# A change to a kernel

A Trainium2 kernel in raw Bass. Each change is traced through the code before it is run; then its result is given, and at the end why.

## The inputs

The reference program's inputs, by name, type and shape:

~~~text
x: float32 [8, 256, 256]
ctx_1024: float32 [8, 77, 256]
fside_BxS2_0: float32 [8, 77]
mask_BxS2_bk0: bool [8, 77]
g_xattn: float32 [4]
g_ffn: float32 [4]
L0_xattn_Wq: float32 [256, 256]
L0_xattn_bq: float32 [256]
L0_xattn_Wk: float32 [256, 256]
L0_xattn_bk: float32 [256]
L0_xattn_Wv: float32 [256, 256]
L0_xattn_bv: float32 [256]
L0_ffn_gate_w: float32 [8, 256]
L0_ffn_gate_bias: float32 [8]
L0_ffn_w1: float32 [8, 256, 256]
L0_ffn_w3: float32 [8, 256, 256]
L0_ffn_w2: float32 [8, 256, 256]
L0_ffn_sw1: float32 [512, 256]
L0_ffn_sw3: float32 [512, 256]
L0_ffn_sw2: float32 [256, 512]
L1_xattn_Wq: float32 [256, 256]
L1_xattn_Wk: float32 [256, 256]
L1_xattn_Wv: float32 [256, 256]
L1_xattn_Wo: float32 [256, 256]
L1_ffn_centroids: float32 [8, 256]
L1_ffn_ln_g: float32 [8, 256]
L1_ffn_ln_b: float32 [8, 256]
L1_ffn_w1: float32 [8, 256, 1024]
L1_ffn_b1: float32 [8, 1024]
L1_ffn_w2: float32 [8, 1024, 256]
L1_ffn_b2: float32 [8, 256]
L2_xattn_ln_x_g: float32 [256]
L2_xattn_ln_x_b: float32 [256]
L2_xattn_ln_l_g: float32 [256]
L2_xattn_ln_l_b: float32 [256]
L2_xattn_q_gamma: float32 [64]
L2_xattn_k_gamma: float32 [64]
L2_xattn_W_q: float32 [256, 256]
L2_xattn_W_kv: float32 [256, 512]
L2_xattn_W_out: float32 [256, 256]
L2_xattn_b_out: float32 [256]
L2_ffn_Ws1: float32 [256, 128]
L2_ffn_Ws2: float32 [128, 256]
L2_ffn_W1: float32 [8, 256, 128]
L2_ffn_W2: float32 [8, 128, 256]
L2_ffn_Wr: float32 [256, 8]
L3_xattn_Wq: float32 [256, 256]
L3_xattn_bq: float32 [256]
L3_xattn_Wkv: float32 [256, 512]
L3_xattn_bkv: float32 [512]
L3_xattn_Wp: float32 [256, 256]
L3_xattn_bp: float32 [256]
L3_ffn_Wg: float32 [256, 8]
L3_ffn_bg: float32 [8]
L3_ffn_We: float32 [8, 256, 256]
L3_ffn_be: float32 [8, 256]
~~~

## The kernel

This version passes the check below. Parts that the changes do not touch are left out, as marked.

~~~python
from contextlib import ExitStack
import concourse.bass as bass
import numpy as np
from concourse import mybir
F32 = mybir.dt.float32
BF16 = mybir.dt.bfloat16
I32 = mybir.dt.int32
U8 = mybir.dt.uint8
ALU = mybir.AluOpType
ACT = mybir.ActivationFunctionType
AX_X = mybir.AxisListType.X
P = 128
BATCH, SEQ, DIM = 8, 256, 256
TOKENS = BATCH * SEQ
TILES = TOKENS // P
TPB = SEQ // P
KD = DIM // P
KEYS = 77
CTX = BATCH * KEYS
EXPERTS = 8
LN_EPS = 1e-5
ROOM = 4608
def wait(eng, sem, value):
    if isinstance(value, int) and value <= 0:
        return
    eng.wait_ge(sem, value)
# ... lines 27 to 29 left out
def steps(eng, n, body):
    body(0)
    with eng.Fori(1, n - 1) as i:
        body(i)
    body(n - 1)
# ... lines 35 to 46 left out
def nth(ap, i):
    if isinstance(i, int):
        return ap[:, i, :]
    return ap[:, bass.ds(i, 1), :].rearrange("p a d -> p (a d)")
def span(i, width):
    return slice(i * width, (i + 1) * width) if isinstance(i, int) else bass.ds(i * width, width)
class Chip:
# ... lines 54 to 57 left out
        self.xnT = sb("xnT", [P, KD, TOKENS], F32)
        self.ident = sb("ident", [P, P], F32)
        self.gate = sb("gate", [P, 8], F32)
        self.powers = sb("powers", [P, 4], F32)
        self.keep = sb("keep", [P, TILES, DIM], F32)
        self.bank = ctx.enter_context(nc.psum_tensor("bank", [P, 8, 512], F32))
        self.ctxT = sb("ctxT", [P, KD, CTX], F32)
        self.room = sb("room", [P, ROOM], F32)
# ... lines 66 to 73 left out
    def sb(self, name, shape, dt):
        return self.ctx.enter_context(self.nc.sbuf_tensor(name, shape, dt))
class Logits:
    def __init__(self, chip):
        self.chip, self.taken = chip, 0
# ... lines 79 to 87 left out
        for _ in range(n):
# ... lines 89 to 95 left out
class Stage:
    def __init__(self, chip, name, ctx):
        self.chip, self.nc, self.name, self.ctx = chip, chip.nc, name, ctx
    def sb(self, name, shape, dt=F32):
        return self.ctx.enter_context(self.nc.sbuf_tensor(f"{self.name}_{name}", shape, dt))
    def sem(self, name):
        semaphore = self.nc.alloc_semaphore(name=f"{self.name}_{name}")
        self.chip.finished.append(semaphore)
        return semaphore
# ... lines 105 to 107 left out
        self.areas, self.used = areas, [0] * len(areas)
# ... lines 109 to 162 left out
        self.chip, self.banks, self.depth = st.chip, banks, depth
        self.keep, self.keep_again, self.affine, self.share = keep, keep_again, affine, share
        self.xn = st.sb("xn", [P, depth, DIM])
        self.x_updated = st.sem("x_updated")
# ... lines 167 to 177 left out
        before = t - self.depth + 1
# ... lines 179 to 192 left out
    def gpsimd(self, pool, t, u, n=1):
        self.main.power(pool, t, u, n)
        if self.twice is not None:
            self.twice.power(pool, t, u, n)
    def tensor(self, pe, t, u):
        pe.wait_ge(self.main.normed, t + 1)
        wait(pe, self.copied, t - len(self.banks) + 1)
        for k in range(KD):
            last = pe.transpose(self.banks[u % len(self.banks)][:, k * P:(k + 1) * P], self.xn[:, u, k * P:(k + 1) * P],
                                self.chip.ident[:, :])
        last.then_inc(self.transposed, 1)
# ... lines 204 to 208 left out
        bank = self.banks[u % len(self.banks)]
# ... lines 210 to 220 left out
        self.norm, self.per = norm, norm.depth // 2
        self.groups = TILES // self.per
    def group(self, g):
        return [(t, t % self.norm.depth) for t in range(self.per * g, self.per * g + self.per)]
    def vector(self, dve, before=lambda g: None):
# ... lines 226 to 232 left out
    def gpsimd(self, pool):
        for g in range(self.groups):
            self.norm.gpsimd(pool, *self.group(g)[0], self.per)
    def tensor(self, pe, tiles=range(TILES)):
        for t in tiles:
            self.norm.tensor(pe, t, t % self.norm.depth)
    def scalar(self, act, tiles=range(TILES)):
        for t in tiles:
            self.norm.scalar(act, t, t % self.norm.depth)
class Loads:
    def __init__(self, chip, name):
        self.chip, self.at, self.copies = chip, 0, []
        self.loaded = chip.nc.alloc_semaphore(name=f"{name}_loaded")
    def place(self, dram, *shape, parts=P):
        n = int(np.prod(shape))
        room = self.chip.room[0:parts, self.at:self.at + n]
# ... lines 249 to 260 left out
        for room, dram in self.copies:
            sp.dma_start(room, dram).then_inc(self.loaded, 16)
    def tensor_keys(self, pe):
        pass
    def tensor_values(self, pe):
        pass
    def scalar_keys(self, act):
        pass
    def vector_values(self, dve):
        pass
# ... lines 271 to 275 left out
        slots = scratch.rows.rearrange("(p r) d -> p (r d)", p=P)
        size = slots.shape[1] // parts
        self.slots = slots[:, part * size:(part + 1) * size]
        self.strips, self.width = strips, size // strips
# ... lines 280 to 294 left out
        norm = NextNorm(st, [chip.bank[:, n, :] for n in (6, 7)], depth=8)
        tiles = AllTiles(norm)
        per = tiles.per
# ... lines 298 to 304 left out
        block = ctx.enter_context(nc.Block())
# ... lines 306 to 326 left out
        def _(pool):
            pool.wait_ge(powers_ready, 4)
            pool.wait_ge(small_loaded, 48)
            tiles.gpsimd(pool)
        @block.tensor
        def _(pe):
            pe.wait_ge(small_loaded, 48)
            tiles.tensor(pe, halves[0])
            pe.wait_ge(context_loaded, 16)
            ahead.tensor_keys(pe)
            tiles.tensor(pe, halves[1])
            ahead.tensor_values(pe)
        @block.scalar
        def _(act):
            act.wait_ge(small_loaded, 48)
            act.activation(chip.gate[:, :], raw_gate[:, :], ACT.Tanh).then_inc(gate_ready, 1)
            tiles.scalar(act, halves[0])
            ahead.scalar_keys(act)
            tiles.scalar(act, halves[1])
# ... lines 346 to 356 left out
        self.kT_projected, self.kT_ready = st.sem("kT_projected"), st.sem("kT_ready")
        self.v_projected, self.v_ready = st.sem("v_projected"), st.sem("v_ready")
        self.groups = [(m, h) for m in range(KD) for h in range(2)]
# ... lines 360 to 362 left out
    def tensor_keys(self, pe):
        self.ready(pe)
        for m, h in self.groups:
            for k in range(KD):
                last = pe.matmul(self.k_bank[2 * m + h][:, 0:self.HALF], self.w["Wk"][:, k, m * P:(m + 1) * P],
                                 self.chip.ctxT[:, k, h * self.HALF:(h + 1) * self.HALF], start=(k == 0), stop=(k == KD - 1))
            last.then_inc(self.kT_projected, 1)
    def tensor_values(self, pe):
        for b in range(BATCH):
            wait(pe, self.v_ready, b - 1)
            for k in range(KD):
                last = pe.matmul(self.v_bank[b % 2][0:KEYS, 0:DIM], self.chip.ctxT[:, k, b * KEYS:(b + 1) * KEYS],
                                 self.w["Wv"][:, k, :], start=(k == 0), stop=(k == KD - 1))
            last.then_inc(self.v_projected, 1)
    def scalar_keys(self, act):
        self.ready(act)
        for m, h in self.groups:
            act.wait_ge(self.kT_projected, 2 * m + h + 1)
            act.activation(self.kT[:, m, h * self.HALF:(h + 1) * self.HALF], self.k_bank[2 * m + h][:, 0:self.HALF],
                           ACT.Identity, bias=self.bias["bk"][:, m:m + 1]).then_inc(self.kT_ready, 1)
    def vector_values(self, dve):
        self.ready(dve)
        for b in range(BATCH):
            dve.wait_ge(self.v_projected, b + 1)
            dve.tensor_tensor(self.v[:, b, :], self.v_bank[b % 2][0:KEYS, 0:DIM], self.bv[:, :],
                              ALU.add).then_inc(self.v_ready, 1)
# ... lines 389 to 392 left out
        bank = chip.bank
# ... lines 394 to 397 left out
        norm = NextNorm(st, [bank[:, 7, :]], keep=chip.keep)
# ... lines 399 to 417 left out
        block = ctx.enter_context(nc.Block())
        @block.sync
        def _(sp):
            def chunk(i, u):
                feed.sync(sp, i, u)
                clearing.sync(sp, 2 * i + u)
            pairs(sp, feed.chunks, chunk)
            clearing.finish(sp)
# ... lines 426 to 544 left out
        def _(pool):
            def batch(b, ahead):
                for u in range(TPB):
                    norm.gpsimd(pool, TPB * b + u, u)
                for u in range(2):
                    feed.low(pool, b, u)
            batches(pool, batch)
# ... lines 552 to 556 left out
class HeadsAhead(Loads):
    HALF = CTX // 2
    def __init__(self, chip, a, layer):
        super().__init__(chip, f"l{layer}x")
        pre = f"L{layer}_xattn_"
        self.layer, self.key_bias = layer, layer == 1
        self.values_ahead = layer == 3
        self.w = {n: self.weights(a[pre + n]) for n in ("Wk", "Wv", "Wq", "Wo")}
        self.head_of = self.place(a["head_of"], CHUNK_HEADS)
        if self.key_bias:
            self.bias = self.place(a["key_bias"].partition_broadcast(P), CTX)
# ... lines 568 to 573 left out
        if self.key_bias:
            self.bias_rows = self.place(None, CTX // 2).bitcast(BF16)
# ... lines 576 to 582 stand in the diff
        self.kT_projected, self.kT_ready = sem("kT_projected"), sem("kT_ready")
        self.q0_projected, self.q0_ready = sem("q0_projected"), sem("q0_ready")
        self.v_projected, self.v_ready = sem("v_projected"), sem("v_ready")
        self.bias_ready = sem("bias_ready")
    def sem(self, name):
        semaphore = self.chip.nc.alloc_semaphore(name=f"heads{self.layer}_{name}")
        self.sems.append(semaphore)
        return semaphore
# ... lines 591 to 593 left out
    def tensor_keys(self, pe, chunks=range(KD)):
        pe.wait_ge(self.loaded, 16 * len(self.copies))
        for m in chunks:
            for h in range(2):
                wait(pe, self.kT_ready, 2 * m - 1 + h)
# ... lines 599 to 603 left out
    def scalar_keys(self, act, chunks=range(KD)):
        act.wait_ge(self.loaded, 16 * len(self.copies))
        for m in chunks:
            for h in range(2):
                act.wait_ge(self.kT_projected, 2 * m + h + 1)
                act.activation(self.kT[:, m, h * self.HALF:(h + 1) * self.HALF], self.ring[h][:, 0:self.HALF], ACT.Identity,
                               bias=0.0 if self.key_bias else self.bk[:, m:m + 1]).then_inc(self.kT_ready, 1)
    def bias_rooms(self, st):
        self.bias_parts = [st.sb(f"bias_{n}", [P, CTX], BF16) for n in ("high", "mid")]
    def vector_bias(self, dve):
        bias, rows = self.bias, self.bias_rows
        high, mid = self.bias_parts
# ... lines 616 to 619 left out
        chain(dve.tensor_copy(high[:, :], bias))
        chain(dve.tensor_copy(rows[0:1, :], high[0:1, :]))
        chain(dve.tensor_tensor(bias, bias, high[:, :], ALU.subtract))
        chain(dve.tensor_copy(mid[:, :], bias))
        chain(dve.tensor_copy(rows[32:33, :], mid[32:33, :]))
        chain(dve.tensor_tensor(rows[64:65, :], bias[64:65, :], mid[64:65, :], ALU.subtract))
# ... lines 626 to 631 stand in the diff
                                 self.chip.xnT[:, k, 0:SEQ], start=(k == 0), stop=(k == KD - 1))
        last.then_inc(self.q0_projected, 1)
    def scalar_queries(self, act):
        act.wait_ge(self.q0_projected, 1)
        for m in range(KD):
            act.activation(self.qT[:, m, :], self.ring[0][:, m * SEQ:(m + 1) * SEQ], ACT.Identity,
# ... lines 638 to 643 stand in the diff
                    last = pe.matmul(self.v_bank[n % 2][:, b % 2 * DIM:(b % 2 + 1) * DIM],
# ... lines 645 to 647 left out
    def vector_values(self, dve, twos):
        for n in twos:
            dve.wait_ge(self.v_projected, n + 1)
            dve.tensor_tensor(self.v1[:, 2 * n:2 * n + 2, :, 0:HEAD],
                              self.v_bank[n % 2].rearrange("p (b h d) -> p b h d", b=2, h=HEADS),
                              self.bv[:, :].rearrange("p (h d) -> p h d", h=HEADS).unsqueeze(1).to_broadcast(
                                  [KEYS, 2, HEADS, HEAD]), ALU.add).then_inc(self.v_ready, 1)
def multi_head_attention(chip, given, layer, gate, norm_args, feed, clear=None, areas=()):
    nc = chip.nc
    key_bias = given.key_bias
    with ExitStack() as ctx:
        st = LentStage(chip, f"l{layer}x", ctx, areas)
        bank = chip.bank
# ... lines 661 to 663 left out
        norm = NextNorm(st, [n_bank], **norm_args(st))
# ... lines 665 to 669 left out
        v_parts = [st.sb(f"v_{n}", [KEYS, BATCH, HEADS * (HEAD + 1)], BF16) for n in ("high", "low")]
        v_now = [st.sb(f"v_{n}_now", [KEYS, HEADS * (HEAD + 1)], BF16) for n in ("high", "low")]
# ... lines 672 to 676 left out
        probsT = [st.sb(f"probsT_{n}", [KEYS, HEADS * P], BF16) for n in ("high", "low")]
# ... lines 678 to 681 left out
        if key_bias:
            bias_rows = given.bias_rows
            ones = st.sb("ones", [P, P], BF16)
# ... lines 685 to 690 left out
        v_ready = st.sem("v_ready")
# ... lines 692 to 709 left out
        out_ready = st.sem("out_ready")
        x_biased = st.sem("x_biased")
        width = GROUP * KEYS
        block = ctx.enter_context(nc.Block())
        @block.sync
        def _(sp):
            if clearing is not None:
                for n in range(clearing.strips):
                    clearing.sync(sp, n)
            feed.sync_all(sp)
            if clearing is not None:
                clearing.finish(sp)
# ... lines 722 to 1022 left out
def latent_attention(chip, given):
    nc = chip.nc
    gate, both = 2, 2 * DIM
    with ExitStack() as ctx:
        st = Stage(chip, "l2x", ctx)
        bank = chip.bank
# ... lines 1029 to 1031 left out
        norm = NextNorm(st, [n_bank])
# ... lines 1033 to 1061 left out
        sem = st.sem
# ... lines 1063 to 1079 left out
        out_ready, x_biased = sem("out_ready"), sem("x_biased")
# ... lines 1081 to 1085 left out
        block = ctx.enter_context(nc.Block())
# ... lines 1087 to 1255 left out
        def _(act):
# ... lines 1257 to 1295 left out
            def square_projections(b, u):
                t = TPB * b + u
                act.wait_ge(qk_copied, 2 * t + 2)
                wait(act, summed, t)
                act.activation(square[:, :], qk[:, u, :], ACT.Square).then_inc(squared, 1)
# ... lines 1301 to 1318 left out
            def copy_probsT(b, i):
# ... lines 1320 to 1323 left out
                act.activation(probsT[:, 2 * m, 1:3, u * P:(u + 1) * P],
                               p_bank[0][:, P:3 * P].rearrange("p (a n) -> p a n", a=TPB), ACT.Copy).then_inc(even_copied, 1)
            def copy_mixedT(b):
                act.wait_ge(attended, TPB * b + TPB)
                wait(act, out_ready, TPB * b)
                act.activation(mixedT[:, :, :].rearrange("p k n -> p (k n)"), o_bank[:, 0:KD * SEQ],
                               ACT.Copy).then_inc(mixedT_ready, 1)
# ... lines 1331 to 1348 left out
            def batch(b, ahead):
                first, second = is_step(b, 0), is_step(b, 1)
                copy_probsT(b, 0)
                if not first:
# ... lines 1353 to 1355 left out
                if not (first or second):
                    norm.scalar(act, TPB * b - 2 * TPB, 0)
# ... lines 1358 to 1368 stand in the diff
                    exponents(b + 1, 3)
                copy_probsT(b, 3)
# ... lines 1371 to 1383 left out
        def _(dve):
# ... lines 1385 to 1408 left out
            def norm_context_keys():
                for b in range(BATCH + 2):
# ... lines 1411 to 1418 left out
                    if b >= 2:
                        dve.wait_ge(c_rooted, b - 1)
                        heads = c_k[:, b - 2, :].rearrange("p (h d) -> p h d", d=L2_HEAD)
# ... lines 1422 to 1424 left out
            def rms_sums(b, u):
# ... lines 1426 to 1432 left out
            def rms_norm(b, u):
                heads = qk[:, u, :].rearrange("p (h d) -> p h d", h=2 * L2_HEADS)
                dve.wait_ge(rooted, TPB * b + u + 1)
                dve.tensor_tensor(heads, heads,
                                  rms[:, 2, :].unsqueeze(2).to_broadcast([P, 2 * L2_HEADS, L2_HEAD]),
                                  ALU.mult).then_inc(qk_normed, 1)
# ... lines 1439 to 1457 left out
            def update_x(t, u):
                dve.wait_ge(out_ready, t + 1)
                dve.wait_ge(x_biased, t + 1)
                dve.scalar_tensor_tensor(out=nth(chip.x, t), in0=y_bank[:, 0:DIM], scalar=chip.gate[:, gate:gate + 1],
                                         in1=nth(chip.x, t), op0=ALU.mult, op1=ALU.add).then_inc(norm.x_updated, 1)
# ... lines 1463 to 1477 left out
            def batch(b, ahead):
# ... lines 1479 to 1487 left out
                if ahead >= 2:
                    rms_sums(b + 2, 0)
                if ahead >= 1:
                    invert_sums(b + 1, 1)
# ... lines 1492 to 1510 stand in the diff
            batches(dve, batch)
            for u in range(TPB):
# ... lines 1513 to 1516 left out
        def _(pool):
            def root(sums, ready, count, done):
                pool.wait_ge(ready, count)
# ... lines 1520 to 1531 left out
            def place_context(b):
                wait(pool, scores_ready, SH * b - SH)
                k_now = slot_of(kT, b)
                for k in range(KD):
                    pool.tensor_copy(k_now[:, k * L2_KEYS:k * L2_KEYS + KEYS],
                                     c_kT[:, k, span(b, KEYS)]).then_inc(c_kT_placed, 1)
# ... lines 1538 to 1580 left out
        self.eng, self.sem, self.count = eng, sem, 0
# ... lines 1582 to 1585 left out
class Feed:
    def __init__(self, st, dram, high, low, chunk, name=""):
        self.dram, self.high_part, self.low_part, self.chunk = dram, high, low, chunk
        self.chunks = dram.shape[1] // chunk
        self.staging = st.sb(f"{name}staging", [P, 2, chunk])
        self.loaded = [st.sem(f"{name}weights_loaded{u}") for u in range(2)]
        self.high_ready = st.sem(f"{name}high_ready")
# ... lines 1593 to 1599 left out
    def high(self, act, i, u):
# ... lines 1601 to 1604 left out
    def low(self, eng, i, u):
# ... lines 1606 to 1625 left out
def relu_square_experts(chip, a, ahead):
    nc = chip.nc
    gate = 4 + 2
    with ExitStack() as ctx:
        st = Stage(chip, "l2f", ctx)
        bank = chip.bank
        norm = NextNorm(st, [bank[:, n, :] for n in (6, 7)], depth=8)
        sb, sem = st.sb, st.sem
        ws1, ws2 = sb("Ws1", [P, KD, P]), sb("Ws2", [P, DIM])
        order, ones = sb("order", [P, EXPERTS]), sb("ones", [P, P])
        logits, rest, work = (sb(n, [P, TILES, EXPERTS]) for n in ("logits", "rest", "work"))
        first, prob = sb("first", [P, TILES, EXPERTS]), sb("prob", [P, TILES, EXPERTS])
        top, second, column = (sb(n, [P, TILES]) for n in ("top", "second", "column"))
        used, count = sb("used", [P, 1]), sb("count", [1, 1], I32)
        blocks, width = 4, 512
        per = width // P
        r, h = sb("r", [P, width]), sb("h", [P, width])
        s_r, s_h = sb("shared_r", [P, blocks, width]), sb("shared_h", [P, blocks, width])
        w1, w2 = sb("W1", [P, KD, P]), sb("W2", [P, DIM])
        loaded, logits_ready, routed, chained = sem("loaded"), sem("logits_ready"), sem("routed"), sem("chained")
# ... lines 1646 to 1651 stand in the diff
                sp.dma_start(order[:, :], a["order"].partition_broadcast(P)).then_inc(loaded, 16)
                sp.dma_start(ws1[:, :, :], load_rows(a["L2_ffn_Ws1"])).then_inc(loaded, 16)
# ... lines 1654 to 1679 stand in the diff
                act.activation(second[:, :], second[:, :], ACT.Exp).then_inc(exp_ready, 1)
# ... lines 1681 to 1691 stand in the diff
                chain(dve.memset(ones[:, :], 1.0))
                dve.wait_ge(loaded, 48)
                dve.wait_ge(logits_ready, 1)
                chain(dve.tensor_copy(logits[:, :, :], bank[:, 0, 0:TILES * EXPERTS].rearrange(
                    "p (t e) -> p t e", t=TILES)))
                pick_largest(dve, chain, logits, order, first, work, column)
                chain(dve.tensor_reduce(top[:, :], logits[:, :, :], AX_X, ALU.max))
                chain(dve.scalar_tensor_tensor(out=rest[:, :, :], in0=first[:, :, :], scalar=-HIDE, in1=logits[:, :, :],
                                               op0=ALU.mult, op1=ALU.add))
                chain(dve.tensor_reduce(second[:, :], rest[:, :, :], AX_X, ALU.max))
                chain(dve.tensor_tensor(second[:, :], second[:, :], top[:, :], ALU.subtract))
                dve.sem_inc(exp_wanted, 1)
                dve.wait_ge(exp_ready, 1)
# ... lines 1705 to 1771 stand in the diff
                            dve.wait_ge(r_ready, blocks * e + n + 1)
                            wait(dve, y_ready, TILES * e + n * per)
                            dve.tensor_tensor(h[:, :], r[:, :], r[:, :], ALU.mult).then_inc(h2_ready, 1)
                            for j in range(per):
                                t = n * per + j
                                dve.wait_ge(y_ready, TILES * e + t + 1)
                                share = prob[:, t, e:e + 1] if isinstance(e, int) else prob[:, t, bass.ds(e, 1)]
                                dve.scalar_tensor_tensor(out=chip.x[:, t, :], in0=bank[:, 1, 0:DIM], scalar=share,
                                                         in1=chip.x[:, t, :], op0=ALU.mult,
# ... lines 1781 to 1820 stand in the diff
    return dram[bass.ds(i, 1), :, :].rearrange("a p m -> p (a m)")
def linear_experts(chip, a, high, low, out):
    nc = chip.nc
    gate = 4 + 3
    with ExitStack() as ctx:
        st = Stage(chip, "l3f", ctx)
        bank = chip.bank
        sb, sem = st.sb, st.sem
# ... lines 1829 to 1832 left out
        first, second = (sb(n, [P, TILES, EXPERTS]) for n in ("first", "second"))
# ... lines 1834 to 1837 left out
        loaded, logits_ready, chained = sem("loaded"), sem("logits_ready"), sem("chained")
# ... lines 1839 to 1841 left out
        bias_ready, experts_ready, added, x_done = sem("bias_ready"), sem("experts_ready"), sem("added"), sem("x_done")
        passed, stored = sem("passed"), sem("stored")
        halves = EXPERTS // 2
        block = ctx.enter_context(nc.Block())
# ... lines 1846 to 1954 left out
class Scratch:
    def __init__(self, nc, name, slots):
        self.tiles = slots // P
        self.rows = nc.dram_tensor(f"{name}_rows", [slots, DIM], F32, kind="Internal").ap()
        self.results = nc.dram_tensor(f"{name}_results", [slots, DIM], F32, kind="Internal").ap()
# ... lines 1960 to 1963 left out
        self.picks, self.tiles = picks, slot_tiles(picks)
        sb, sem = st.sb, st.sem
# ... lines 1966 to 1969 left out
        self.earlier, self.ones = sb("earlier", [P, P], BF16), sb("ones", [P, P], BF16)
        self.starts = sb("starts", [P, TILES])
        self.before = sb("before", [P, EXPERTS, EXPERTS])
# ... lines 1973 to 1982 left out
        self.expert = sb("expert", [P, self.tiles])
# ... lines 1984 to 1996 left out
        width = TILES * EXPERTS
# ... lines 1998 to 2053 left out
class SharedExperts:
    WIDTH, CHUNKS = 2 * P, 4
# ... lines 2056 to 2058 left out
        self.chip, self.weights, self.half_gate = st.chip, weights, half_gate
        self.bank = st.chip.bank
        width, chunks = self.WIDTH, self.CHUNKS
        self.x_high, self.x_low = (st.sb(n, [P, 2, KD, width], BF16) for n in ("x_high", "x_low"))
        self.hidden_high, self.hidden_low = (st.sb(n, [P, 2, chunks, width], BF16) for n in ("s_high", "s_low"))
        self.squash, self.hidden = (st.sb(n, [P, 2, width]) for n in ("s_squash", "s_hidden"))
        self.x_high_ready, self.x_low_ready, self.h_ready, self.squashed = (st.sem(n) for n in (
            "x_high_ready", "x_low_ready", "s_h_ready", "s_squashed"))
        self.gated, self.hidden_ready, self.high_ready, self.low_ready = (st.sem(n) for n in (
            "s_gated", "s_hidden_ready", "s_high_ready", "s_low_ready"))
        self.out_ready, self.out_free = st.sem("s_out_ready"), st.sem("s_out_free")
    def up(self, pe, n, s):
        width = self.WIDTH
# ... lines 2072 to 2132 left out
    def add(self, dve, n):
        for j in range(self.TILES_EACH):
            t = self.TILES_EACH * n + j
            dve.wait_ge(self.out_ready, t + 1 + self.LEAD)
            dve.scalar_tensor_tensor(out=nth(self.chip.x, t), in0=self.bank[:, 4 + j, 0:DIM], scalar=self.half_gate[:, 0:1],
                                     in1=nth(self.chip.x, t), op0=ALU.mult, op1=ALU.add).then_inc(self.out_free, 1)
# ... lines 2139 to 2144 left out
    gate = 4 + 0
    with ExitStack() as ctx:
        st = Stage(chip, "l0f", ctx)
        bank = chip.bank
        sb, sem = st.sb, st.sem
# ... lines 2150 to 2152 left out
        width = split.shape[3]
# ... lines 2154 to 2160 left out
        loaded, logits_ready, chained = sem("loaded"), sem("logits_ready"), sem("chained")
        shared = SharedExperts(st, [weights[:, n, experts_width:] for n in range(2)], half_gate)
        blocks = TOKENS // SharedExperts.WIDTH
# ... lines 2164 to 2167 left out
            def _(sp):
                sp.dma_start(bg[:, :], a["L0_ffn_gate_bias"].partition_broadcast(P)).then_inc(loaded, 16)
                sp.dma_start(order[:, :], a["order"].partition_broadcast(P)).then_inc(loaded, 16)
                sort.sync(sp, a)
                for n in range(clearing.strips):
                    clearing.sync(sp, n)
                clearing.finish(sp)
# ... lines 2175 to 2234 left out
            def _(pool):
                pool.wait_ge(sort.slots_ready, 1)
                pool.wait_ge(clearing.cleared, 16 * clearing.strips)
                for k in range(2):
                    for t in range(TILES):
                        scatter_rows(pool, sort.slot[k], t, chip.keep, scratch, scattered)
                pool.wait_ge(scattered, 16 * 2 * TILES)
# ... lines 2242 to 2251 left out
            high_ready, low_ready, hidden_passed = sem3("high_ready"), sem3("low_ready"), sem3("hidden_passed")
            block = inner.enter_context(nc.Block())
            @block.sync
            def _(sp):
                lanes.sync(sp, placed, h_ready)
# ... lines 2257 to 2317 left out
    def __init__(self, st, split, width, slots, room=None):
        self.split, self.width, self.slots = split, width, slots
        self.room = room or st.sb("placed", [P, slots, 2, width], BF16)
# ... lines 2321 to 2346 left out
class SlotLanes:
    AHEAD = 4
    def __init__(self, st, scratch, turn_bank, n, expert_of, room=None, constants=None, behind=1):
        self.chip, self.scratch, self.turn_bank, self.n, self.behind = st.chip, scratch, turn_bank, n, behind
        self.groups = -(-n // self.AHEAD)
# ... lines 2352 to 2371 left out
    def expert(self, eng, j):
        at = self.expert_of[0:1, j:j + 1] if isinstance(j, int) else self.expert_of[0:1, bass.ds(j, 1)]
        return eng.value_load(at, min_val=0, max_val=EXPERTS - 1)
# ... lines 2375 to 2507 left out
def combine(chip, name, ahead, sort, scratch, weight, norm_args, shared=None, left=(), areas=()):
    with ExitStack() as inner:
        st = LentStage(chip, name, inner, areas)
        groups = 4
        per = TILES // groups
# ... lines 2513 to 2516 left out
        heads = isinstance(ahead, HeadsAhead)
# ... lines 2518 to 2524 left out
        def _(sp):
            if not heads:
                sp.wait_ge(gathered[groups - 1], 16 * per * sort.picks)
            ahead.sync(sp)
        @block.gpsimd
        def _(pool):
            for g in range(groups + early):
                for t in range(per * g, min(per * g + per, TILES)):
                    for k in range(sort.picks):
                        gather_rows(pool, sort.slot[k], t, targets[k], scratch, gathered[g])
                if g >= early:
                    norm.gpsimd(pool, *buffers(g - early)[0], per)
        @block.vector
        def _(dve):
            def add_up(g):
                dve.wait_ge(gathered[g], 16 * per * sort.picks)
# ... lines 2541 to 2548 left out
            def group(g):
# ... lines 2550 to 2554 left out
            for n in left:
                if n + 1 in left:
                    shared.low_x(dve, n + 1, (n + 1) % 2)
# ... lines 2558 to 2568 stand in the diff
            for n in left:
# ... lines 2570 to 2574 left out
            if heads:
# ... lines 2576 to 2594 left out
def relu_experts(chip, a, weights, split_before, ahead):
    nc = chip.nc
    gate = 4 + 1
    with ExitStack() as ctx:
# ... lines 2599 to 2604 left out
        per_expert = KD * hidden_width + chunks * DIM
# ... lines 2606 to 2611 left out
        high, low = (weights[:, n, :] for n in range(2))
        split = weights[:, :, :].rearrange("p w (e n) -> p w e n", e=EXPERTS)
        loaded, logits_ready, chained = sem("loaded"), sem("logits_ready"), sem("chained")
# ... lines 2615 to 2656 stand in the diff
                chip.logits.rest(pe, logits_ready)
                pe.wait_ge(loaded, 16)
                sort.tensor(pe, bank[:, 1, :], bank[:, 2, :])
            @block.scalar
# ... lines 2661 to 2668 stand in the diff
                dve.wait_ge(loaded, 16)
                dve.wait_ge(logits_ready, 1)
                chain(dve.tensor_copy(nearness[:, :, :], bank[:, 0, 0:TILES * EXPERTS].rearrange(
                    "p (t e) -> p t e", t=TILES)))
                chain(dve.tensor_reduce(weight[:, :], nearness[:, :, :], AX_X, ALU.max))
                dve.sem_inc(tanh_wanted, 1)
                pick_largest(dve, chain, nearness, order, mask, work, column)
                dve.wait_ge(tanh_ready, 1)
# ... lines 2677 to 2688 stand in the diff
                pool.wait_ge(scattered, 16 * TILES)
        with ExitStack() as inner:
            st2 = LentStage(chip, "l1r", inner, [chip.room])
# ... lines 2692 to 2696 left out
            hidden = [chip.keep[:, u * lane_tiles:(u + 1) * lane_tiles, :].rearrange("p a n -> p (a n)") for u in range(2)]
            places = chip.xnT[:, :, :].rearrange("p k n -> p (k n)").bitcast(BF16).rearrange(
# ... lines 2699 to 2702 left out
            h_ready, biased, high_ready, low_ready = (st2.sem(nm) for nm in (
# ... lines 2704 to 2706 left out
            def _(sp):
                lanes.sync(sp, placed, h_ready)
            @block.gpsimd
            def _(pool):
                lanes.gpsimd_loop(pool, lambda i, q: None)
# ... lines 2712 to 2775 left out
def layer1(chip, a, given, ahead):
    with ExitStack() as ctx:
# ... lines 2778 to 2781 left out
        with ExitStack() as inner:
            lent = [weights[:, n, part:].bitcast(F32) for n in range(2)]
            staging = 2 * part // TILES
# ... lines 2785 to 2897 left out
~~~

## The check

Each version is built for the chip and then run in the instruction-level simulator with its race detector on. The run must end, and the outputs must be finite and agree with the reference within bounds. A version can fail by a data race, a semaphore race, a deadlock, NaN or inf, wrong values, a read of memory that it has not written, or a refusal by the build. The simulator fills memory that was never written with NaN and refuses most reads of bytes that still belong to an earlier tile.

## Change 1, to the kernel above

~~~diff
--- before.py
+++ after.py
@@ -576,7 +576,7 @@
         if self.values_ahead:
             self.v1 = chip.keep[0:KEYS, :, :].rearrange("p t d -> p (t d)")[:, 0:BATCH * HEADS * (HEAD + 1)].rearrange(
                 "p (b h d) -> p b h d", b=BATCH, h=HEADS)
-        self.ring = [chip.bank[:, n, :] for n in (2, 3)]
+        self.ring = [chip.bank[:, n, :] for n in ((2, 3) if self.key_bias else (4, 5))]
         self.v_bank = [chip.bank[0:KEYS, n, :] for n in (4, 5)]
         self.sems = []
         sem = self.sem
@@ -626,6 +626,8 @@
     def tensor_queries(self, pe, norm):
         pe.wait_ge(norm.copied, TPB)
         pe.wait_ge(self.kT_ready, 2 * KD)
+        if self.values_ahead:
+            pe.wait_ge(self.v_ready, BATCH // 2 - 1)
         for m in range(KD):
             for k in range(KD):
                 last = pe.matmul(self.ring[0][:, m * SEQ:(m + 1) * SEQ], self.w["Wq"][:, k, m * P:(m + 1) * P],
@@ -638,6 +640,8 @@
                            bias=0.0 if self.key_bias else self.bq[:, m:m + 1]).then_inc(self.q0_ready, 1)
     def tensor_values(self, pe, twos):
         for n in twos:
+            if n == 0:
+                pe.wait_ge(self.kT_ready, 2 * KD)
             wait(pe, self.v_ready, n - 1)
             for b in (2 * n, 2 * n + 1):
                 for k in range(KD):
@@ -1358,11 +1362,13 @@
                 for u in range(TPB):
                     if ahead >= 2:
                         copy_projections(b + 2, u)
+                        if u == 1:
+                            square_projections(b + 2, u)
                     if u == 1 and not (first or second):
                         norm.scalar(act, TPB * b - 2 * TPB + 1, 1)
                     if ahead >= 1:
                         exponents(b + 1, 1 + u)
-                    if ahead >= 2:
+                    if ahead >= 2 and u == 0:
                         square_projections(b + 2, u)
                     copy_probsT(b, 1 + u)
                 if ahead >= 1:
@@ -1492,19 +1498,18 @@
                     maxima(b + 1, 2)
                 if ahead >= 2:
                     rms_norm(b + 2, 0)
+                    rms_sums(b + 2, 1)
                 if behind:
                     update_x(TPB * b - TPB, 0)
                 copy_probsT(b, 2)
                 if ahead >= 2:
-                    rms_sums(b + 2, 1)
+                    rms_norm(b + 2, 1)
                 if ahead >= 1:
                     invert_sums(b + 1, 2)
                     maxima(b + 1, 3)
                 if behind:
                     update_x(TPB * b - TPB + 1, 1)
                 copy_probsT(b, 3)
-                if ahead >= 2:
-                    rms_norm(b + 2, 1)
                 if behind:
                     for u in range(TPB):
                         norm.vector_apply(dve, TPB * b - TPB + u, u)
@@ -1646,6 +1651,16 @@
         exp_ready, exp_wanted, counted, count_ready = sem("exp_ready"), sem("exp_wanted"), sem("counted"), sem("count_ready")
         hidden_ready, relu_ready, squared, out_ready = (sem(n) for n in (
             "hidden_ready", "relu_ready", "squared", "out_ready"))
+        w_loaded, w_used, h_ready, r_ready, h2_ready = (sem(n) for n in (
+            "w_loaded", "w_used", "h_ready", "r_ready", "h2_ready"))
+        y_ready, added = sem("y_ready"), sem("added")
+        tiles = AllTiles(norm)
+        out_half = [bank[:, 2 + j // 2, j % 2 * DIM:(j % 2 + 1) * DIM] for j in range(per)]
+        def if_routed(eng, body):
+            eng.wait_ge(count_ready, 1)
+            n = eng.value_load(count[0:1, 0:1])
+            with eng.If(n != 0):
+                body()
         with nc.Block() as block:
             @block.sync
             def _(sp):
@@ -1654,26 +1669,62 @@
                 sp.dma_start(ws2[:, :], a["L2_ffn_Ws2"]).then_inc(loaded, 16)
                 sp.wait_ge(logits_ready, 1)
                 ahead.sync(sp)
+                def body():
+                    def expert(e):
+                        wait(sp, added, TILES * e)
+                        sp.dma_start(w1[:, :, :].rearrange("p k n -> p (k n)"),
+                                     nth_row(a["L2_ffn_W1"], e)).then_inc(w_loaded, 16)
+                        sp.dma_start(w2[:, :], nth_row(a["L2_ffn_W2"], e)).then_inc(w_loaded, 16)
+                    steps(sp, EXPERTS, expert)
+                if_routed(sp, body)
             @block.tensor
             def _(pe):
                 chip.logits.rest(pe, logits_ready)
                 pe.wait_ge(loaded, 48)
                 for n in range(blocks):
+                    if n == 2:
+                        pe.wait_ge(routed, 1)
+                        pe.matmul(bank[:, 1, 0:1], ones[:, :], used[:, :], start=True, stop=True).then_inc(counted, 1)
                     for k in range(KD):
                         last = pe.matmul(bank[:, 4 + n, :], ws1[:, k, :], chip.xnT[:, k, span(n, width)],
                                          start=(k == 0), stop=(k == KD - 1))
                     last.then_inc(hidden_ready, 1)
-                pe.wait_ge(routed, 1)
-                pe.matmul(bank[:, 1, 0:1], ones[:, :], used[:, :], start=True, stop=True).then_inc(counted, 1)
-                pe.wait_ge(relu_ready, blocks)
+                def body():
+                    def expert(e):
+                        pe.wait_ge(w_loaded, 32 * e + 32)
+                        for n in range(blocks):
+                            wait(pe, h2_ready, blocks * e + n)
+                            for k in range(KD):
+                                last = pe.matmul(bank[:, 0, :], w1[:, k, :], chip.xnT[:, k, n * width:(n + 1) * width],
+                                                 start=(k == 0), stop=(k == KD - 1))
+                            last.then_inc(h_ready, 1)
+                            pe.wait_ge(h2_ready, blocks * e + n + 1)
+                            for j in range(per):
+                                wait(pe, added, TILES * e + n * per + j)
+                                pe.matmul(bank[:, 1, 0:DIM], h[:, j * P:(j + 1) * P], w2[:, :], start=True,
+                                          stop=True).then_inc(y_ready, 1)
+                    steps(pe, EXPERTS, expert)
+                if_routed(pe, body)
                 def results(n):
                     pe.wait_ge(squared, n + 1)
                     for j in range(per):
                         wait(pe, norm.x_updated, per * (n - 1) + j + 1)
                         hidden = s_h[:, n, j * P:(j + 1) * P]
-                        pe.matmul(bank[:, 4 + j, 0:DIM], hidden, ws2[:, :], start=True, stop=True).then_inc(out_ready, 1)
-                for n in range(blocks):
-                    results(n)
+                        pe.matmul(out_half[j], hidden, ws2[:, :], start=True, stop=True).then_inc(out_ready, 1)
+                results(0)
+                pe.wait_ge(relu_ready, blocks)
+                ahead.tensor_keys(pe, range(1))
+                results(1)
+                ahead.tensor_keys(pe, range(1, 2))
+                results(2)
+                tiles.tensor(pe, range(per))
+                ahead.tensor_values(pe, range(2))
+                results(3)
+                tiles.tensor(pe, range(per, 2 * per))
+                ahead.tensor_values(pe, range(2, 4))
+                tiles.tensor(pe, range(2 * per, 3 * per))
+                ahead.tensor_queries(pe, norm)
+                tiles.tensor(pe, range(3 * per, TILES))
             @block.scalar
             def _(act):
                 act.wait_ge(exp_wanted, 1)
@@ -1681,11 +1732,24 @@
                 for n in range(blocks):
                     act.wait_ge(hidden_ready, n + 1)
                     act.activation(s_r[:, n, :], bank[:, 4 + n, :], ACT.Relu).then_inc(relu_ready, 1)
+                def body():
+                    def expert(e):
+                        for n in range(blocks):
+                            act.wait_ge(h_ready, blocks * e + n + 1)
+                            wait(act, h2_ready, blocks * e + n)
+                            act.activation(r[:, :], bank[:, 0, :], ACT.Relu).then_inc(r_ready, 1)
+                    steps(act, EXPERTS, expert)
+                if_routed(act, body)
+                ahead.scalar_keys(act)
+                tiles.scalar(act, range(3 * per))
+                ahead.scalar_queries(act)
+                tiles.scalar(act, range(3 * per, TILES))
             @block.gpsimd
             def _(pool):
                 for n in range(blocks):
                     pool.wait_ge(relu_ready, n + 1)
                     pool.tensor_tensor(s_h[:, n, :], s_r[:, n, :], s_r[:, n, :], ALU.mult).then_inc(squared, 1)
+                tiles.gpsimd(pool)
             @block.vector
             def _(dve):
                 chain = Chain(dve, chained)
@@ -1705,67 +1769,11 @@
                 chain(dve.tensor_scalar(second[:, :], second[:, :], 1.0, None, ALU.add))
                 chain(dve.reciprocal(second[:, :], second[:, :]))
                 chain(dve.tensor_scalar(second[:, :], second[:, :], 1.0, None, ALU.is_ge))
+                dve.tensor_reduce(used[:, :], second[:, :], AX_X, ALU.add).then_inc(routed, 1)
                 chain(dve.tensor_tensor(prob[:, :, :], first[:, :, :], wide(second), ALU.mult))
-                dve.tensor_reduce(used[:, :], second[:, :], AX_X, ALU.add).then_inc(routed, 1)
                 chain(dve.tensor_scalar(prob[:, :, :], prob[:, :, :], chip.gate[:, gate:gate + 1], None, ALU.mult))
                 dve.wait_ge(counted, 1)
                 dve.tensor_copy(count[:, :], bank[0:1, 1, 0:1]).then_inc(count_ready, 1)
-                def add(n):
-                    for j in range(per):
-                        t = per * n + j
-                        dve.wait_ge(out_ready, t + 1)
-                        dve.scalar_tensor_tensor(out=nth(chip.x, t), in0=bank[:, 4 + j, 0:DIM],
-                                                 scalar=chip.gate[:, gate:gate + 1], in1=nth(chip.x, t), op0=ALU.mult,
-                                                 op1=ALU.add).then_inc(norm.x_updated, 1)
-                steps(dve, blocks, add)
-        w_loaded, w_used, h_ready, r_ready, h2_ready = (sem(n) for n in (
-            "w_loaded", "w_used", "h_ready", "r_ready", "h2_ready"))
-        y_ready, added = sem("y_ready"), sem("added")
-        def if_routed(eng, body):
-            n = eng.value_load(count[0:1, 0:1])
-            with eng.If(n != 0):
-                body()
-        with nc.Block() as block:
-            @block.sync
-            def _(sp):
-                def body():
-                    def expert(e):
-                        wait(sp, added, TILES * e)
-                        sp.dma_start(w1[:, :, :].rearrange("p k n -> p (k n)"),
-                                     nth_row(a["L2_ffn_W1"], e)).then_inc(w_loaded, 16)
-                        sp.dma_start(w2[:, :], nth_row(a["L2_ffn_W2"], e)).then_inc(w_loaded, 16)
-                    steps(sp, EXPERTS, expert)
-                if_routed(sp, body)
-            @block.tensor
-            def _(pe):
-                def body():
-                    def expert(e):
-                        pe.wait_ge(w_loaded, 32 * e + 32)
-                        for n in range(blocks):
-                            wait(pe, h2_ready, blocks * e + n)
-                            for k in range(KD):
-                                last = pe.matmul(bank[:, 0, :], w1[:, k, :], chip.xnT[:, k, n * width:(n + 1) * width],
-                                                 start=(k == 0), stop=(k == KD - 1))
-                            last.then_inc(h_ready, 1)
-                            pe.wait_ge(h2_ready, blocks * e + n + 1)
-                            for j in range(per):
-                                wait(pe, added, TILES * e + n * per + j)
-                                pe.matmul(bank[:, 1, 0:DIM], h[:, j * P:(j + 1) * P], w2[:, :], start=True,
-                                          stop=True).then_inc(y_ready, 1)
-                    steps(pe, EXPERTS, expert)
-                if_routed(pe, body)
-            @block.scalar
-            def _(act):
-                def body():
-                    def expert(e):
-                        for n in range(blocks):
-                            act.wait_ge(h_ready, blocks * e + n + 1)
-                            wait(act, h2_ready, blocks * e + n)
-                            act.activation(r[:, :], bank[:, 0, :], ACT.Relu).then_inc(r_ready, 1)
-                    steps(act, EXPERTS, expert)
-                if_routed(act, body)
-            @block.vector
-            def _(dve):
                 def body():
                     def expert(e):
                         for n in range(blocks):
@@ -1781,40 +1789,21 @@
                                                          op1=ALU.add).then_inc(added, 1)
                     steps(dve, EXPERTS, expert)
                 if_routed(dve, body)
-        with nc.Block() as block:
-            tiles = AllTiles(norm)
-            @block.tensor
-            def _(pe):
-                ahead.tensor_keys(pe, range(1))
-                tiles.tensor(pe, range(4))
-                ahead.tensor_keys(pe, range(1, 2))
-                tiles.tensor(pe, range(4, 8))
-                ahead.tensor_values(pe, range(2))
-                tiles.tensor(pe, range(8, 12))
-                ahead.tensor_values(pe, range(2, 4))
-                ahead.tensor_queries(pe, norm)
-                tiles.tensor(pe, range(12, TILES))
-            @block.scalar
-            def _(act):
-                ahead.scalar_keys(act, range(1))
-                tiles.scalar(act, range(4))
-                ahead.scalar_keys(act, range(1, 2))
-                tiles.scalar(act, range(4, 12))
-                ahead.scalar_queries(act)
-                tiles.scalar(act, range(12, TILES))
-            @block.gpsimd
-            def _(pool):
-                tiles.gpsimd(pool)
-            @block.vector
-            def _(dve):
-                for g in range(tiles.groups + 1):
-                    if g < tiles.groups:
+                def add(n):
+                    for j in range(per):
+                        t = per * n + j
+                        dve.wait_ge(out_ready, t + 1)
+                        dve.scalar_tensor_tensor(out=nth(chip.x, t), in0=out_half[j], scalar=chip.gate[:, gate:gate + 1],
+                                                 in1=nth(chip.x, t), op0=ALU.mult, op1=ALU.add).then_inc(norm.x_updated, 1)
+                for g in range(blocks + 1):
+                    if g < blocks:
+                        add(g)
                         norm.vector_stats(dve, *tiles.group(g))
                     if g > 0:
                         for t, u in tiles.group(g - 1):
                             norm.vector_apply(dve, t, u)
-                    if g >= 2:
-                        ahead.vector_values(dve, range(2 * g - 4, 2 * g - 2) if g < tiles.groups else ())
+                    if 2 <= g < blocks:
+                        ahead.vector_values(dve, range(2 * g - 4, 2 * g - 2))
 def nth_row(dram, i):
     if isinstance(i, int):
         return dram[i]
@@ -2558,11 +2547,11 @@
                 shared.vector(dve, n, n % 2)
                 if n - 1 in left:
                     shared.add(dve, n - 1)
-            if heads:
-                ahead.vector_bias(dve)
             for g in range(groups + 1):
                 if g == 1 and left:
                     shared.add(dve, left[-1])
+                if g == groups - 1 and heads:
+                    ahead.vector_bias(dve)
                 group(g)
         @block.tensor
         def _(pe):
@@ -2615,42 +2604,39 @@
         scattered = sem("scattered")
         tanh_wanted, tanh_ready = sem("tanh_wanted"), sem("tanh_ready")
         columns_loaded = sem("columns_loaded")
-        chunk, slots = 1024, 4
-        group = slots
+        chunk, slots, in_room = 1024, 8, 4
         first = split_before // chunk
-        groups = (EXPERTS * per_expert // chunk - first) // group
-        by_gpsimd = groups // 2
-        staging = chip.room[:, 0:slots * chunk].rearrange("p (s n) -> p s n", s=slots)
+        pieces = EXPERTS * per_expert // chunk - first
+        spare = chip.xnT[:, :, :].rearrange("p k n -> p (k n)")
+        staging = [span_of[:, n * chunk:(n + 1) * chunk] for span_of, many in ((chip.room, in_room), (spare, slots - in_room))
+                   for n in range(many)]
         w_loaded, w_split = [sem(f"w_loaded{q}") for q in range(slots)], [sem(f"w_split{q}") for q in range(slots)]
         high_ready = sem("w_high_ready")
-        def load_weights(sp, g):
-            for n in range(group):
-                c, turn = group * g + n, g
-                wait(sp, w_split[n % slots], turn)
-                sp.dma_start(staging[:, n % slots, :], a["L1_ffn_weights"][:, span(first + c, chunk)]).then_inc(
-                    w_loaded[n % slots], 16)
-        def high_parts(act, g):
-            for n in range(group):
-                c, turn = group * g + n, g
-                act.wait_ge(w_loaded[n % slots], 16 * turn + 16)
-                act.activation(high[:, span(first + c, chunk)], staging[:, n % slots, :], ACT.Copy).then_inc(high_ready, 1)
-        def low_parts(eng, g):
-            for n in range(group):
-                c = group * g + n
-                eng.wait_ge(high_ready, c + 1)
-                eng.tensor_tensor(low[:, span(first + c, chunk)], staging[:, n % slots, :], high[:, span(first + c, chunk)],
-                                  ALU.subtract).then_inc(w_split[n % slots], 1)
+        def load_weights(sp, c):
+            wait(sp, w_split[c % slots], c // slots)
+            sp.dma_start(staging[c % slots], a["L1_ffn_weights"][:, span(first + c, chunk)]).then_inc(w_loaded[c % slots], 16)
+        def high_part(act, c):
+            act.wait_ge(w_loaded[c % slots], 16 * (c // slots) + 16)
+            act.activation(high[:, span(first + c, chunk)], staging[c % slots], ACT.Copy).then_inc(high_ready, 1)
+        def low_part(dve, c):
+            dve.wait_ge(high_ready, c + 1)
+            dve.tensor_tensor(low[:, span(first + c, chunk)], staging[c % slots], high[:, span(first + c, chunk)],
+                              ALU.subtract).then_inc(w_split[c % slots], 1)
         with nc.Block() as block:
             @block.sync
             def _(sp):
                 sp.dma_start(order[:, :], a["order"].partition_broadcast(P)).then_inc(loaded, 16)
                 sort.sync(sp, a)
-                load_weights(sp, 0)
+                for c in range(in_room):
+                    load_weights(sp, c)
+                sp.wait_ge(logits_ready, 1)
+                for c in range(in_room, slots):
+                    load_weights(sp, c)
                 sp.dma_start(columns[:, :, :], a["L1_ffn_columns"]).then_inc(columns_loaded, 16)
                 for rows, w in ((latent_g, "ln_l_g"), (latent_b, "ln_l_b")):
                     sp.dma_start(rows[:, :], a[f"L2_xattn_{w}"]).then_inc(columns_loaded, 16)
-                for g in range(1, groups):
-                    load_weights(sp, g)
+                for c in range(slots, pieces):
+                    load_weights(sp, c)
                 sp.wait_ge(columns_loaded, 16 * 3)
             @block.tensor
             def _(pe):
@@ -2661,8 +2647,8 @@
             def _(act):
                 act.wait_ge(tanh_wanted, 1)
                 act.activation(weight[:, :], weight[:, :], ACT.Tanh, scale=0.5).then_inc(tanh_ready, 1)
-                for g in range(groups):
-                    high_parts(act, g)
+                for c in range(pieces):
+                    high_part(act, c)
             @block.vector
             def _(dve):
                 chain = Chain(dve, chained)
@@ -2677,12 +2663,10 @@
                 chain(dve.tensor_scalar(weight[:, :], weight[:, :], 0.5, 0.5, ALU.mult, ALU.add))
                 chain(dve.tensor_scalar(weight[:, :], weight[:, :], chip.gate[:, gate:gate + 1], None, ALU.mult))
                 sort.vector(dve, chain, [mask], bank[:, 1, :], bank[:, 2, :])
-                for g in range(by_gpsimd, groups):
-                    low_parts(dve, g)
+                for c in range(pieces):
+                    low_part(dve, c)
             @block.gpsimd
             def _(pool):
-                for g in range(by_gpsimd):
-                    low_parts(pool, g)
                 pool.wait_ge(sort.slots_ready, 1)
                 for t in range(TILES):
                     scatter_rows(pool, sort.slot[0], t, chip.keep, scratch, scattered)
~~~

### Trace

1. The hunks, in the diff's order.
- `HeadsAhead.ring`: banks 4, 5 where `key_bias` is false; 2, 3 stay for layer 1.
- `tensor_queries`: a new wait on `v_ready`.
- `tensor_values`: a new wait on `kT_ready` at n == 0.
- Latent attention, ACT: `square_projections(b + 2, 1)` moves before `exponents`.
- Latent attention, DVE: `rms_sums(b + 2, 1)` and `rms_norm(b + 2, 1)` move earlier.
- `relu_square_experts`: three blocks become one. The count matmul comes after hidden n = 1, shared results go to `out_half` in banks 2 and 3, and keys, values, queries and transposes interleave.
- `combine`: `vector_bias` moves to g == groups - 1.
- `relu_experts`: eight staging slots, four in `room` and four in `xnT`; all low parts go to DVE.

2. Are the values and queries guarded in banks 4 and 5? Layer 3 has `ring` = banks 4, 5 and `v_bank` = banks 4, 5. Keys m = 0, 1 with h = 0, 1 need `kT_ready` 0, 0, 1, 2, and ACT raises it to 4. Values n = 0 then waits `self.kT_ready, 2 * KD` = 4, so ACT's reads are over. Values n = 2 and n = 3 wait `v_ready` 1 and 2. Queries write bank 4, last read for n = 2, and `pe.wait_ge(self.v_ready, BATCH // 2 - 1)` = 3 covers that read. The hidden banks 4 to 7 are free because `pe.wait_ge(relu_ready, blocks)` precedes the keys. These reuses are ordered.

3. Does latent attention gain a cycle? ACT's moved square waits `summed` at t = 2(b + 2) + 1, met by `rms_sums(b + 2, 0)`, which DVE issues earlier. On DVE, `rms_sums(b + 2, 1)` now precedes `update_x(TPB * b - TPB, 0)`. It needs the square, hence the projection of that tile by PE. Whether PE issues that projection before an out-projection that needs the first `update_x` is in lines left out, so this stays open. `rms_norm(b + 2, 0)` still precedes the second sums, so the reader of `rms[:, 2, :]` is issued before the sums that release the next root.

4. Is `count` read before it is written? The three compute engines and SP now run `eng.wait_ge(count_ready, 1)` before `value_load`. DVE waits `counted`, copies from bank 1, increments `count_ready` and then waits on it too. PE's count matmul waits `routed`, raised by the reduction into `used`, whose input `second` was chained. `prob` follows on DVE through chained operations. PE blocks in `if_routed` after hidden n = 3; neither ACT's relus nor DVE's count needs anything later from PE. No cycle is found.

5. Does the routed body conflict with what follows? PE leaves the body before results and transposes, so `xnT` is not rewritten under its matmuls: ACT's `tiles.scalar` waits for later transposes. Banks 0 and 1 have no later user here. DVE's updates to `chip.x` in the body precede `add` on DVE. After the last expert nothing waits for `added` = 128 before `add(3)` touches tile 15. Many DVE instructions lie between, with waits in lines left out, and this path needs a nonzero count. It is a minor open point.

6. Run the interleaving for a deadlock. DVE does add(0), stats 0; add(1), stats 1, apply 0-3; add(2), stats 2, apply 4-7, values 0-1; add(3), stats 3, apply 8-11, values 2-3; apply 12-15. PE's results(1) waits `x_updated` 1..4 from add(0). results(2) waits 5..8. Transposes 0-3 need `normed` 4, given at g = 1. Values 0-1 precede results(3), which add(3) awaits. Values 2-3 need `v_ready` 1 and 2, given at g = 2. Transposes 8-11 need apply 8-11, which needs slots 0-3 freed by the first transposes. ACT finishes four key copies, tiles 0-11, queries, then 12-15. The printed orders advance to the end.

7. What do the new result operands share? `out_half = [bank[:, 2 + j // 2, j % 2 * DIM:(j % 2 + 1) * DIM] ...]` with per = 4 gives j = 0: bank 2, columns 0-255; j = 1: bank 2, columns 256-511; j = 2 and 3: bank 3. The old code used `bank[:, 4 + j, 0:DIM]`, one bank per j. Each matmul increments `out_ready` separately.

8. Trace results(0). The wait on `x_updated` is for j - 3, so values -3, -2, -1, 0: none. PE issues j = 0 and, with no wait, j = 1. When j = 0 completes, `out_ready` is 1. DVE passes `dve.wait_ge(out_ready, t + 1)` for t = 0 and reads bank 2, all 128 partitions. PE is then writing bank 2 for j = 1. Could something hold PE? Nothing printed does; only `out_ready` >= 2 would, and DVE waits for just 1. The bytes are disjoint, but the Trainium skill's PSUM page says a TensorE write and a VectorE read of one bank and quadrant collide even at disjoint columns, and that a guard must be by bank. This is a real unordered bank access.

9. The same question for a middle trip, results(1). j = 0 waits `x_updated` 1, which is DVE having finished t = 0. DVE then reads t = 1 from bank 2's upper half if `out_ready` is 2, while PE writes t = 4 into its lower half. results(3) repeats this with t = 9 against t = 12. Bank 3 has the same pairs. No value mixing follows from the start flag: each matmul is a whole group, and clearing bits leaves data.

10. Is `xnT` free as staging in `relu_experts`? It holds 2 * 2048 = 4096 floats, four chunks of 1024; `room` gives 4096 of 4608. SP waits `sp.wait_ge(logits_ready, 1)` before slots 4-7, and `logits.rest` is the printed PE reader of `xnT`. Chunk 8 waits `w_split[0]` 1, chunk 15 waits `w_split[7]` 1, chunk 16 waits `w_split[0]` 2. Each slot has its own load semaphore. DVE's low part has the same operand kinds as before, SBUF only. Pool now waits only for slots before its scatters. The hunk holds.

11. The moved `vector_bias` reads loaded rows and runs on DVE before group 3; its readers outside lie in lines not printed. PE's `tensor_keys` and `tensor_queries` as printed show no wait on `bias_ready`.

12. Weighing: the latent order and the end of the routed body stay unknown or conditional. The bank sharing in steps 8 and 9 lies on the ordinary path of every run and no printed wait orders it. The forecast is a data race of the PSUM bank kind between PE's matmul into `out_half[1]` and DVE's read of `out_half[0]`. The chief doubt is whether the detector judges by bank or by bytes; by bytes the accesses are disjoint and the version would probably pass.

Verdict before the run: it fails with a data race (chance of passing: 42 in 100).

### Result

The version failed with a data race.

~~~text
PsumBankConflict: PSUM bank conflict (core 0): DVE READ(bank) and the earlier PE WRITE(bank) both use PSUM bank 2, partitions 0-31, and nothing orders them: the earlier instruction is PE instruction #5892 and engine DVE is only synchronized with PE instructions through #5891.
Prior Instruction I-14058 :  PE Matmult out=[dt.float32@bank_set+1280:[[4096, 128], [1, 256]]] in=[dt.float32@l2f_Ws2_set:[[256, 128], [1, 256]], dt.float32@l2f_shared_h_set+128:[[2048, 128], [1, 128]]] start_tensor_calc=True stop_tensor_calc=True tile_size=(128, 128) tile_position=(0, 0)  update:S[l2f_out_ready]++1
Current Instruction I-14655 : DVE TensorScalarPtr wait:S[l2f_out_ready]>=1 out=[dt.float32@x_res_set:[[4096, 128], [1, 256]]] in=[dt.float32@bank_set+1024:[[4096, 128], [1, 256]], dt.float32@gate_set+6:[[8, 128], [1, 1]], dt.float32@x_res_set:[[4096, 128], [1, 256]]] op0=AluOpType.mult reverse0=False op1=AluOpType.add reverse1=False apply_transpose=False is_tensor_scalar_addr=False is_scalar_tensor_tensor=True is_tensor_tensor_scan=False negate_second_output=False  update:S[l2f_x_updated]++1
~~~

## Trying a fix

Steps 8 and 9 found this: PE #5892 writes bank 2 at `out_half[1]` (+1280), while DVE, released by `l2f_out_ready` >= 1, reads `out_half[0]` (+1024). Alternating banks with a two-tile reuse wait supplies order without claiming the routed body's bank 1.

~~~diff
--- before.py
+++ after.py
@@ -1656,5 +1656,5 @@
         y_ready, added = sem("y_ready"), sem("added")
         tiles = AllTiles(norm)
-        out_half = [bank[:, 2 + j // 2, j % 2 * DIM:(j % 2 + 1) * DIM] for j in range(per)]
+        out_half = [bank[:, 2 + j % 2, 0:DIM] for j in range(per)]
         def if_routed(eng, body):
             eng.wait_ge(count_ready, 1)
@@ -1709,5 +1709,5 @@
                     pe.wait_ge(squared, n + 1)
                     for j in range(per):
-                        wait(pe, norm.x_updated, per * (n - 1) + j + 1)
+                        wait(pe, norm.x_updated, per * n + j - 1)
                         hidden = s_h[:, n, j * P:(j + 1) * P]
                         pe.matmul(out_half[j], hidden, ws2[:, :], start=True, stop=True).then_inc(out_ready, 1)
~~~

Tile t now writes bank 2 + t % 2 only after `x_updated` reaches t - 1, so DVE has finished tile t - 2, the bank's last reader. The new risk is a deadlock: results(3) needs 14 updates, hence `add(3)` under way, but values 0-1 and transposes 0-3 are issued before it. A later fault in this merged block or in layer 3 may still have been hidden, which keeps the forecast below certainty. Chance of passing: 77 in 100.

The patched version passed the check.

The run confirms that banks 2 and 3, taken in turn with the wait `per * n + j - 1`, satisfy the detector, and that the feared deadlock does not occur; the patched version was not run on a chip. The patch cures the fault. It gives up depth: two results may stand unread, not four. By the printed lines, banks 0 to 3 could keep four, with a further wait on `added` for bank 1; that wait would have to stand inside the routed body, since nothing raises `added` when the body is skipped. This was not tried. No hunk was tested alone.

## Why change 1 failed

The deciding rule comes from the skill's PSUM page: a PE write and a DVE read of one bank and quadrant must be ordered, disjoint columns included. The passing kernel gave each j its own bank, 4 to 7, and its `x_updated` wait held PE until that bank's previous tile had been read. On hardware, overlapping accesses raise PSUM_COLLISION (status 1004), with mostly wrong reads.

The trace in hindsight. Step 8 decided it. Its aside that "only `out_ready` >= 2 would" hold PE is wrong: a DVE wait for 2 would hold DVE until j = 1 was done, while PE could be held only by a wait of its own, in `results` the one on `x_updated`, and for tiles 0 to 3 none is emitted. Step 9's other pairs recount correctly, but the message names only step 8's pair. One small slip is in step 2, "need `kT_ready` 0, 0, 1, 2": `2 * m - 1 + h` gives -1, 0, 1, 2, which likewise emits no wait for the first two. The class `PsumBankConflict` and the words "both use PSUM bank 2, partitions 0-31", for operands in disjoint columns, settle step 12's doubt: the detector judges by bank and quadrant here, not by bytes. Steps 3 and 11, and step 10's reliance on `logits.rest`, rested on left-out lines; the patched version's pass shows no detected fault there. Step 5's `added` = 128 still has no wait of its own in the patched version, though waits on `x_updated` order that update before `add(3)`; whether any run took that branch is not shown.

To carry over. When a change packs several PSUM results, each with its own semaphore increment, into one bank, check that each read is ordered against PE's other writes into the same bank and quadrant: either the write waits for the read, or the read waits for the write. Disjoint columns give no protection.
